# A change to a kernel

A Trainium2 kernel in raw Bass. Each change is traced through the code before it is run; then its result is given, and at the end why.

## The inputs

The reference program's inputs, by name, type and shape:

~~~text
L0_attn_x: float32 [8, 512, 128]
L0_attn_Wq: float32 [128, 128]
L0_attn_bq: float32 [128]
L0_attn_Wk: float32 [128, 128]
L0_attn_bk: float32 [128]
L0_attn_Wv: float32 [128, 128]
L0_attn_bv: float32 [128]
L0_attn_Wo: float32 [128, 128]
L0_attn_bo: float32 [128]
L0_attn_head_mask: float32 [16]
L0_ffn_Wfc_s: float32 [128, 512]
L0_ffn_bfc_s: float32 [512]
L0_ffn_Wproj_s: float32 [512, 128]
L0_ffn_bproj_s: float32 [128]
L0_ffn_Wr: float32 [128, 8]
L0_ffn_Wfc: float32 [8, 128, 512]
L0_ffn_bfc: float32 [8, 512]
L0_ffn_Wproj: float32 [8, 512, 128]
L0_ffn_bproj: float32 [8, 128]
~~~

## The kernel

This version passes the check below. Parts that the changes do not touch are left out, as marked.

~~~python
import struct
import concourse.bass as bass
from concourse import mybir
from contextlib import ExitStack
B, S, C = 8, 512, 128
H, D = 16, 8
J = 4
HG = H // J
P = 128
NT = S // P
PARTS = 3
PR = PARTS * D
# ... lines 13 to 15 left out
SH = 96
E, F = 8, 512
# ... lines 18 to 20 left out
TWO_MINUS_ONES = struct.unpack("f", struct.pack("I", 0xBF80BF80))[0]
# ... lines 22 to 25 left out
TH = TR // P
TILES = K2 * B * S // TR + E - 1
REGION = B * S + TR
ROW = C + 1
DEEP = 4
# ... lines 31 to 36 left out
def block_kernel(nc, x, WqT, WkT, WvT, WoT, bq, bk, bv, bo, head_mask, W1, b1, W2, b2, Wr, ident, iota8,
                 tri, region_at, row_ids, dump_ids, thresholds, tri8, tile_ids, tile_slots, region_row, out):
    f32, bf16, u32 = mybir.dt.float32, mybir.dt.bfloat16, mybir.dt.uint32
# ... lines 40 to 45 left out
    with ctx:
        def sb(name, shape, dt=f32):
            return ctx.enter_context(nc.sbuf_tensor(name, shape, dt))
        def sem(name):
            return ctx.enter_context(nc.semaphore(name))
        wq_sb, wk_sb, wv_sb = sb("wq_sb", [P, C]), sb("wk_sb", [P, C]), sb("wv_sb", [P, C])
        wo_sb = sb("wo_sb", [P, C])
        bq_sb, bk_sb = sb("bq_sb", [P, 1]), sb("bk_sb", [P, 1])
        bv_sb, bo_sb = sb("bv_sb", [P, C]), sb("bo_sb", [P, C])
        mask_sb = sb("mask_sb", [P, 1])
# ... lines 56 to 59 left out
        id_sb, id_bf = sb("id_sb", [P, P]), sb("id_bf", [P, P], bf16)
        iota_sb = sb("iota_sb", [P, E])
        neg_half, e_const = sb("neg_half", [P, B * NT]), sb("e_const", [P, B * NT])
        x_sb = sb("x_sb", [P, B * NT, C])
        stats = sb("stats", [P, B * NT, 6])
        mean, mean_d = sb("mean", [P, B * NT]), sb("mean_d", [P, B * NT])
        dev, mean_d2 = sb("dev", [P, B * NT]), sb("mean_d2", [P, B * NT])
        quarter, mean_d2q = sb("quarter", [P, NT]), sb("mean_d2q", [P, NT])
        neg_mean, neg_shift = sb("neg_mean", [P, NT]), sb("neg_shift", [P, NT])
# ... lines 69 to 74 stand in the diff
        v_all = sb("v_all", [P, B, NT, C])
        q_op = [sb(f"q_op{g}", [P, J, S], bf16) for g in range(HG)]
        k_op = [sb(f"k_op{g}", [P, J, S], bf16) for g in range(HG)]
        v_op = sb("v_op", [P, HG, NT, J, 32])
# ... lines 79 to 84 left out
        o_all = sb("o_all", [P, S // 32, HG, D])
# ... lines 86 to 89 left out
        top_i = sb("top_i", [P, NT, 8], u32)
# ... lines 91 to 93 left out
        dump_sb = sb("dump_sb", [P, K2 * E, TH, 1], u32)
        fill_sb = sb("fill_sb", [P, E, TH, ROW])
# ... lines 96 to 113 left out
        parts = probs.rearrange("p i j s -> p (i j s)").bitcast(bf16)[:, 0:DEEP * 2 * PARTS * S]
        parts = parts.rearrange("p (u w k s) -> p u w k s", u=DEEP, w=2, k=PARTS)
        at = [0]
        def place(rows, *shape):
# ... lines 118 to 138 left out
        ps = ctx.enter_context(nc.psum_tensor("ps", [P, 8, 512], f32))
        s_w1st, s_wom = sem("first_weights_loaded"), sem("wo_masked")
        s_apc = sem("projection_copied")
        s_wo, s_x, s_w, s_wffn = sem("wo_loaded"), [sem("x_loaded0"), sem("x_loaded1")], sem("weights_loaded"), sem("ffn_weights_loaded")
        s_const, s_idbf, s_pad = sem("constants_set"), sem("id_bf_set"), sem("padding_set")
        s_st, s_ve, s_rstd = sem("ln_steps"), sem("ln_var_eps"), sem("ln_rstd")
        s_xn, s_xnTp, s_xnT = sem("xn_ready"), sem("xnT_in_psum"), sem("xnT_ready")
        s_qp, s_kp, s_vp = sem("q_in_psum"), sem("k_in_psum"), sem("v_in_psum")
        s_qk32, s_hi, s_rest = sem("qk32_ready"), sem("first_parts_ready"), sem("rest_ready")
        s_mid, s_lo, s_v, s_scr = sem("second_parts_ready"), sem("third_parts_ready"), sem("v_stored"), [sem(f"scratch_stored{u}") for u in range(DEEP)]
# ... lines 149 to 153 left out
        s_vop, s_pv = sem("v_op_ready"), sem("pv_key_tiles_done")
# ... lines 155 to 158 left out
        s_fillrows, s_sl, s_yn, s_bn = sem("filling_rows_set"), sem("slot_sums"), sem("y_ready"), sem("ln2_begun")
# ... lines 160 to 163 left out
        s_put, s_fill, s_route = sem("slots_written"), sem("filling_written"), sem("routing_constants")
# ... lines 165 to 173 left out
        def wait(eng, s, n):
            if not (isinstance(n, int) and n <= 0):
                eng.wait_ge(s, n)
        def pairs(eng, body):
            with eng.Fori(0, B // 2 - 1) as it:
                body(it * 2, 0)
                body(it * 2 + 1, 1)
            body(B - 2, 0)
            body(B - 1, 1)
        def sequences(body):
            for b in range(B):
                body(b)
# ... lines 186 to 195 stand in the diff
        MX_STEP, YT_STEP = 7, 11
        AP_STEP = -10
        ROUTER_STEP, LOGITS_STEP = 0, 18
        ROUTER_PAIRS = (1, 2, 3, 4, 5)
        RANKS_AT, RANKS_STEP = 13, 31
        PUT_STEPS = (2, 5, 8, 11, 14, 17, 20, 23)
# ... lines 202 to 207 stand in the diff
            return J if isinstance(b, int) and b == B - 1 and hg >= HG - 2 else 2
        N_MAT = 4
        L2 = 9
        N_PAD = 5 + HG
        HALF_OUT = 16
# ... lines 213 to 215 left out
        ORDER = [("shared" if c == "s" else "routed", int(b)) for c, b in "r0 s4 r1 r4 s5 r5 r6 s6 r7 s7".split()]
        block = ctx.enter_context(nc.Block())
        @block.sync
        def _(sp):
            by_tile = x.rearrange("(n p) c -> p n c", p=P)
            first, others = TILE_PARTS
            sp.dma_start(x_sb[:, first, :], by_tile[:, first, :]).then_inc(s_x[0], 16)
            for dst, src in ((id_sb, ident), (wq_sb, WqT), (wk_sb, WkT)):
                sp.dma_start(dst[:, :], src).then_inc(s_w1st, 16)
            for dst, src in ((bq_sb, bq), (bk_sb, bk)):
                sp.dma_start(dst[:, :], src.rearrange("(c o) -> c o", o=1)).then_inc(s_w1st, 16)
            sp.dma_start(wv_sb[:, :], WvT).then_inc(s_w1st, 16)
            sp.dma_start(x_sb[:, others, :], by_tile[:, others, :]).then_inc(s_x[1], 16)
            for dst, src in ((bv_sb, bv), (bo_sb, bo)):
                sp.dma_start(dst[:, :], src.partition_broadcast(P)).then_inc(s_w, 16)
            sp.dma_start(iota_sb[:, :], iota8).then_inc(s_w, 16)
            sp.dma_start(mask_sb[:, :], head_mask.rearrange("(c o) -> c o", o=1)).then_inc(s_w, 16)
            sp.dma_start(wr_sb[:, :], Wr).then_inc(s_w, 16)
            for j in range(J):
                src = WoT.rearrange("(g j d) n -> j g d n", g=HG, j=J)[j]
                sp.dma_start(wo_sb[32 * j:32 * j + 32, :], src).then_inc(s_wo, 16)
            for dst, src in ((tri_f, tri), (reg_f, region_at), (thr_sb, thresholds), (tid_sb, tile_ids), (regr_sb, region_row), (tslot_sb, tile_slots)):
                sp.dma_start(dst[:, :], src).then_inc(s_route, 16)
            sp.dma_start(tri8_sb[:, :, :], tri8).then_inc(s_route, 16)
            sp.dma_start(ids_sb[:, :, :], row_ids.rearrange("(n p) k -> p n k", p=P)).then_inc(s_route, 16)
            sp.dma_start(dump_sb[:, :, :, :], dump_ids).then_inc(s_route, 16)
            def store_parts(b, u):
                sp.wait_ge(s_mid, 2 * b + 2)
# ... lines 244 to 246 left out
                sp.dma_start(to_q, parts[:, u, 0, :, :]).then_inc(s_scr[u], 16)
                sp.dma_start(to_k[:, 0:PARTS, :], parts[:, u, 1, :, :]).then_inc(s_scr[u], 16)
                sp.dma_start(to_k[:, PARTS:K_PARTS, :], parts[:, u, 1, 0:K_PARTS - PARTS, :]).then_inc(s_scr[u], 16)
            def load_group(b, hg):
                wait(sp, s_sb, (b * HG + hg - HG + 1) * (J * NT))
                for r in range(PARTS):
                    for scr, op, first in ((q_scr, q_op, 0), (k_scr, k_op, D * r)):
                        src = scr[b, :, :].rearrange("(x h) t -> x h t", h=H)[first:first + PR, J * hg:J * (hg + 1), :]
                        sp.dma_start(op[hg][PR * r:PR * (r + 1), :, :], src).then_inc(s_ld[hg], 16)
            def load_shift(b, hg):
                g = b * HG + hg
                sp.wait_ge(s_mxT, g + 1)
                for a in range(SHIFTS):
                    n = J * NT
                    sp.dma_start(q_op[hg][SH + a:SH + a + 1, :, :].rearrange("o j (n t) -> o (j n) t", t=P),
# ... lines 262 to 277 stand in the diff
                to = slots[E * REGION + TR * n:E * REGION + TR * (n + 1), :].rearrange("(h p) c -> p h c", p=P)
                sp.dma_start(to[:, :, 0:C], zero_sb[:, :, :]).then_inc(s_fill, 16)
                with nc.allow_non_contiguous_dma(reason="row numbers"):
                    sp.dma_start(to[:, :, C:ROW].bitcast(u32), dump_sb[:, E + n, :, :]).then_inc(s_fill, 16)
# ... lines 282 to 288 left out
            def feed(b):
                first, last = isinstance(b, int) and b == 0, isinstance(b, int) and b == B - 1
                for hg in range(HG):
                    if hg == 0:
                        load_group(b, HG - 1)
                    elif not last:
# ... lines 295 to 303 left out
            sp.wait_ge(s_fillrows, 1)
            pad_regs = [sp.alloc_register(f"pad{e}") for e in range(E)]
            sp.load(pad_regs, pad_row[0:1, :])
            for e in range(E):
                at = sp.snap(pad_regs[e], min_val=0, max_val=E * REGION - TR)
                sp.dma_start(slots[bass.ds(at, TR), :].rearrange("(h p) c -> p h c", p=P), fill_sb[:, e, :, :]).then_inc(s_fill, 16)
# ... lines 310 to 315 left out
            def load_tiles(it, n=RING):
                sp.load(row_regs, tab_row[0:1, bass.ds(it * RING, RING)])
                for u in range(n):
# ... lines 319 to 322 left out
                    sp.dma_start(y_tile[:, u, :, :], slots[bass.ds(at, TR), :].rearrange("(h p) c -> p h c", p=P)).then_inc(s_yl[u], 16)
# ... lines 324 to 334 left out
            for b in range(B):
# ... lines 336 to 341 left out
                sp.dma_start(out.rearrange("(n p) c -> p n c", p=P)[:, NT * b:NT * (b + 1), :],
                             x_sb[:, NT * b:NT * (b + 1), :]).then_inc(s_out, 16)
# ... lines 344 to 352 stand in the diff
                nc.gpsimd.tensor_tensor(rstd[:, some], var_eps[:, some], neg_half[:, some], ALU.pow).then_inc(s_rstd, 1)
            def third_parts(b):
                for w in range(2):
                    pool.wait_ge(s_mid, 2 * b + w + 1)
                    nc.gpsimd.tensor_tensor(parts[:, b % DEEP, w, 2, :], rest[:, b % 2, w, :], parts[:, b % DEEP, w, 1, :],
# ... lines 358 to 393 stand in the diff
                pool.wait_ge(s_st, (B // 2) * 7 + b + 1)
                wait(pool, s_yn, b)
                nc.gpsimd.tensor_tensor(mean_d[:, some], even[:, :, 1], odd[:, :, 1], ALU.subtract).then_inc(s_l2, 1)
                nc.gpsimd.tensor_tensor(mean[:, some], even[:, :, 1], odd[:, :, 1], ALU.add).then_inc(s_l2, 1)
                nc.gpsimd.tensor_tensor(dev[:, some], even[:, :, 2], odd[:, :, 2], ALU.add).then_inc(s_l2, 1)
                pool.wait_ge(s_l2, n + 3)
                nc.gpsimd.tensor_tensor(mean_d2[:, some], mean_d[:, some], mean_d[:, some], ALU.mult).then_inc(s_l2, 1)
                nc.gpsimd.tensor_scalar(neg_mean[:, :], mean[:, some], -0.5, None, ALU.mult).then_inc(s_l2, 1)
                nc.gpsimd.tensor_scalar(dev[:, some], dev[:, some], 1.0 / C, EPS, ALU.mult, ALU.add).then_inc(s_l2, 1)
                pool.wait_ge(s_l2, n + 6)
                nc.gpsimd.tensor_tensor(mean_d2q[:, :], mean_d2[:, some], quarter[:, :], ALU.mult).then_inc(s_l2, 1)
                pool.wait_ge(s_l2, n + 7)
                nc.gpsimd.tensor_tensor(var_eps[:, some], mean_d2q[:, :], dev[:, some], ALU.add).then_inc(s_l2, 1)
# ... lines 407 to 409 left out
                nc.gpsimd.tensor_tensor(neg_shift[:, :], neg_mean[:, :], rstd[:, some], ALU.mult).then_inc(s_scale, 1)
# ... lines 411 to 418 left out
            def max_split(g):
                m = mx[:, g % 2, :]
                pool.wait_ge(s_max, (g + 1) * (J * NT // 2))
                wait(pool, s_mxTp, g)
                nc.gpsimd.tensor_copy(mx_parts[:, 0:J * NT], m).then_inc(s_ms, 1)
                pool.wait_ge(s_ms, g + 1)
                nc.gpsimd.tensor_tensor(mx_parts[:, J * NT:2 * J * NT], m, mx_parts[:, 0:J * NT], ALU.subtract).then_inc(s_msp, 1)
            def y_row_ids(b):
                wait(pool, s_put, b * (16 * NC))
                nc.gpsimd.tensor_copy(y2[:, :, :, C].bitcast(u32), ids_sb[:, NT * b:NT * (b + 1), :]).then_inc(s_y, 1)
            def residual(b):
# ... lines 430 to 432 left out
                sl = x_sb[:, b * NT:(b + 1) * NT, :]
                nc.gpsimd.tensor_tensor(sl, sl, projected[:, :].rearrange("p (n c) -> p n c", c=C), ALU.add).then_inc(s_x2, 1)
            def count_rows(b):
                pool.wait_ge(s_ch, b + 1)
                nc.gpsimd.tensor_tensor(sum4[:, :, :], chosen[:, 0:NC // 2, :], chosen[:, NC // 2:NC, :], ALU.add).then_inc(s_sum, 1)
                nc.gpsimd.tensor_tensor(l_diff[:, b * NT:(b + 1) * NT], top8[:, :, 1], top8[:, :, 0], ALU.subtract).then_inc(s_gd, 1)
                pool.wait_ge(s_sum, 2 * b + 1)
                nc.gpsimd.tensor_tensor(sum2[:, :, :], sum4[:, 0:2, :], sum4[:, 2:4, :], ALU.add).then_inc(s_sum, 1)
                pool.wait_ge(s_sum, 2 * b + 2)
                pool.wait_ge(s_cn, (b + 1) * Q)
                nc.gpsimd.tensor_tensor(seq_n[:, :], sum2[:, 0, :], sum2[:, 1, :], ALU.add).then_inc(s_cn, 1)
            def find_slots(b):
                pool.wait_ge(s_cn, (b + 1) * Q + 1)
                pool.wait_ge(s_rk, b + 1)
                nc.gpsimd.tensor_tensor(run_bf[:, :], run_bf[:, :], seq_n[:, :], ALU.add).then_inc(s_cn, 1)
                pool.wait_ge(s_rkc, b + 1)
                nc.gpsimd.tensor_tensor(at_f[:, :, :], at_f[:, :, :], chosen[:, :, :], ALU.mult).then_inc(s_at, 1)
                pool.wait_ge(s_at, 4 * b + 1)
                nc.gpsimd.tensor_tensor(at4[:, :, :], at_f[:, :, 0:E // 2], at_f[:, :, E // 2:E], ALU.add).then_inc(s_at, 1)
                pool.wait_ge(s_at, 4 * b + 2)
                nc.gpsimd.tensor_tensor(at2[:, :, :], at4[:, :, 0:2], at4[:, :, 2:4], ALU.add).then_inc(s_at, 1)
                pool.wait_ge(s_at, 4 * b + 3)
                nc.gpsimd.tensor_tensor(slot_f[:, :], at2[:, :, 0], at2[:, :, 1], ALU.add).then_inc(s_at, 1)
                pool.wait_ge(s_at, 4 * b + 4)
                nc.gpsimd.tensor_copy(slot_u[:, :], slot_f[:, :]).then_inc(s_slot, 1)
            def put_rows(b, i, k):
                if i == 0 and k == 0:
                    pool.wait_ge(s_y, b + 1)
                    pool.wait_ge(s_slot, b + 1)
# ... lines 462 to 486 stand in the diff
                        max_split(g + 2)
                    if n == NC - 1 and b > 0:
# ... lines 489 to 492 left out
                max_split(g + 3)
# ... lines 494 to 497 left out
                if not last:
                    gather_v(b + 1, 0)
                    gather_v(b + 1, 1)
                    max_split(g + 4)
# ... lines 502 to 512 left out
            nc.gpsimd.tensor_tensor(l_exp[:, :], e_const[:, :], l_diff[:, :], ALU.pow).then_inc(s_ge, 1)
# ... lines 514 to 519 left out
            with pool.Fori(0, TILES // TQ) as it:
                for v in range(TQ):
                    put_results(it * TQ + v, v)
# ... lines 523 to 526 left out
            for n, b in enumerate(BY_POOL):
                some, r = slice(NT * b, NT * (b + 1)), r_seq[b]
                gates = top_p[:, :, some].rearrange("p k n -> p n k").unsqueeze(3).to_broadcast([P, NT, K2, C])
                pool.wait_ge(s_rl[b], 16)
                nc.gpsimd.tensor_tensor(r, r, gates, ALU.mult).then_inc(s_partp, 1)
                pool.wait_ge(s_partp, 2 * n + 1)
                nc.gpsimd.tensor_tensor(r[:, :, 0, :], r[:, :, 0, :], r[:, :, 1, :], ALU.add).then_inc(s_partp, 1)
                pool.wait_ge(s_partp, 2 * n + 2)
                nc.gpsimd.tensor_tensor(x_sb[:, some, :], x_sb[:, some, :], r[:, :, 0, :], ALU.add).then_inc(s_finp, 1)
# ... lines 536 to 569 stand in the diff
                    wait(act, s_put, b * (16 * NC))
                    wait(act, s_yTp, b)
                    act.sem_inc(s_nb, 1)
                last = nc.scalar.activation(y2[:, i, :, 0:C], x_sb[:, e_tile(b, i), :].unsqueeze(1).to_broadcast([P, K2, C]),
                                            ACT.Identity, bias=neg_shift[:, i:i + 1], scale=rstd[:, i:i + 1])
                if i == NT - 1:
                    last.then_inc(s_yn, 1)
            def copy_yT(b):
                act.wait_ge(s_yTp, b + 1)
                act.wait_ge(s_vop, (b + 1) * HG)
                nc.scalar.activation(yT[:, b, :], ps[:, BK_M, :], ACT.Copy).then_inc(s_yT, 1)
            def copy_logits(b):
                act.wait_ge(s_lgp, b + 1)
                wait(act, s_rt, b * R)
                nc.scalar.activation(logits[:, :, :], ps[:, BK_M, 0:NT * E].rearrange("p (n e) -> p n e", e=E), ACT.Copy).then_inc(s_lgc, 1)
            def copy_ranks(b):
                act.wait_ge(s_rk, b + 1)
                wait(act, s_slot, b)
                nc.scalar.activation(at_f[:, :, :], ps[:, BK_M, 0:NC * E].rearrange("p (c e) -> p c e", e=E), ACT.Copy).then_inc(s_rkc, 1)
            def copy_projection(b):
                act.wait_ge(s_ap, b + 1)
                wait(act, s_x2, b)
                nc.scalar.activation(projected[:, :], ps[:, BK_M, :], ACT.Copy).then_inc(s_apc, 1)
            def max_out(b, hg):
                g = b * HG + hg
                act.wait_ge(s_mxTp, g + 1)
                if hg >= 2:
                    act.wait_ge(s_sh[hg - 2], (b + 1) * (16 * SHIFTS))
                else:
# ... lines 599 to 604 stand in the diff
                    g = b * HG + hg
                    for i in range(NT):
                        wait(act, s_pv, (g - 1) * NT + i + 1)
                        for j in range(J):
                            n = g * (J * NT) + i * J + j
                            act.wait_ge(s_sb, n + 1)
                            nc.scalar.activation(probs[:, i, j, :], ps[:, BK_S + j % key_banks(b, hg), :],
                                                 ACT.Exp, scale=float(D) ** -0.5).then_inc(s_exp, 1)
                            if i * J + j == MX_STEP:
                                if hg < HG - 1:
                                    max_out(b, hg + 1)
                                elif not last_b:
# ... lines 617 to 629 left out
            def gelus(b):
                par = b % 2
                for c in range(FC):
# ... lines 633 to 635 left out
                    nc.scalar.activation(hid[:, par, c, :], ps[:, UP0 + c, :], ACT.Gelu_apprx_tanh,
                                         bias=b1_sb[:, E, c:c + 1]).then_inc(s_gelu, 1)
# ... lines 638 to 644 left out
            def tile_gelus(t, v):
                par = v % 2
                act.wait_ge(s_w1c, t + 1)
                for c in range(FC):
# ... lines 649 to 652 left out
                    nc.scalar.activation(hid_tile[:, par, c, :], ps[:, BK_TU + 2 * par + c // 2, TR * (c % 2):TR * (c % 2 + 1)],
                                         ACT.Gelu_apprx_tanh, bias=b1_cur[:, v, c:c + 1]).then_inc(s_th, 1)
            for u in range(RING):
                tile_gelus(u, u % TQ)
            with act.Fori(1, TILES // RING) as it:
                for u in range(RING):
                    tile_gelus(it * RING + u, u % TQ)
            for t in range(TILES // RING * RING, TILES):
                tile_gelus(t, t % TQ)
            act.wait_ge(s_tdn, TILES)
            for b in range(EARLY, B):
                gelus(b)
# ... lines 665 to 670 stand in the diff
                    dve.wait_ge(steps, at)
                    nc.vector.tensor_tensor(mean_d[:, some], even[:, :, 1], odd[:, :, 1], ALU.subtract).then_inc(steps, 1)
                    nc.vector.tensor_tensor(mean[:, some], even[:, :, 1], odd[:, :, 1], ALU.add).then_inc(steps, 1)
                    nc.vector.tensor_tensor(dev[:, some], even[:, :, 2], odd[:, :, 2], ALU.add).then_inc(steps, 1)
                elif part == 1:
                    dve.wait_ge(steps, at + 3)
                    nc.vector.tensor_tensor(mean_d2[:, some], mean_d[:, some], mean_d[:, some], ALU.mult).then_inc(steps, 1)
                    nc.vector.tensor_scalar(mean[:, some], mean[:, some], 0.5, None, ALU.mult).then_inc(steps, 1)
                    nc.vector.tensor_scalar(dev[:, some], dev[:, some], 1.0 / C, EPS, ALU.mult, ALU.add).then_inc(steps, 1)
                else:
                    dve.wait_ge(steps, at + 6)
                    nc.vector.scalar_tensor_tensor(out=var_eps[:, some], in0=mean_d2[:, some], scalar=0.25, in1=dev[:, some],
                                                   op0=ALU.mult, op1=ALU.add).then_inc(s_ve, 1)
            def ln1(n):
                some = slice(2 * NT * n, 2 * NT * (n + 1))
                if n < 2:
                    dve.wait_ge(s_x[n], 16)
                for t in range(some.start, some.stop):
                    last = nc.vector.bn_stats(stats[:, t, :], x_sb[:, t, :])
                last.then_inc(s_st, 1)
                for part in range(3):
                    moments(some, s_st, 7 * n + 1, part)
            def normalise(b, par):
                dve.wait_ge(s_rstd, b // 2 + 1)
                wait(dve, s_xnTp, b - 1)
                for i in range(NT):
                    t = e_tile(b, i)
# ... lines 698 to 734 stand in the diff
                if p == 0:
                    wait(dve, s_msp, g - 1)
                bank = BK_A + 2 * (p % 2)
                nc.vector.reduce_max(mx[:, slot % 2, 2 * p:2 * p + 2], ps[:, bank:bank + 2, :], AX.X).then_inc(s_max, 1)
            def out_norm(b, pair, step):
                n = b * (HG // 2) + pair
# ... lines 741 to 745 left out
                elif step == 1:
                    dve.wait_ge(s_ot, n + 1)
                    nc.vector.reciprocal(o_rec[:, :, :], both[:, :, :, 0]).then_inc(s_orec, 1)
                elif step == 2:
# ... lines 750 to 752 left out
                    nc.vector.tensor_tensor(o_all[:, :, 2 * pair:2 * pair + 2, :], both[:, :, :, 1:1 + D],
                                            o_rec[:, :, :].unsqueeze(3).to_broadcast([P, S // 32, 2, D]),
                                            ALU.mult).then_inc(s_onrm, 1)
# ... lines 756 to 759 left out
            def residual(b):
                dve.wait_ge(s_xbo, B)
                dve.wait_ge(s_ap, b + 1)
                sl = x_sb[:, b * NT:(b + 1) * NT, :]
                nc.vector.tensor_tensor(sl, ps[:, BK_M, :].rearrange("p (n c) -> p n c", c=C), sl, ALU.add).then_inc(s_x2, 1)
# ... lines 765 to 798 left out
            def slot_step(b, step):
                if step == 0:
                    dve.wait_ge(s_rk, b + 1)
                    nc.vector.tensor_tensor(at_f[:, :, :], ps[:, BK_M, 0:NC * E].rearrange("p (c e) -> p c e", e=E),
                                            chosen[:, :, :], ALU.mult).then_inc(s_sl, 1)
# ... lines 804 to 807 left out
            def count_step(b, step):
                if step == 0:
                    dve.wait_ge(s_ch, b + 1)
                    dve.wait_ge(s_cn, (b + 1) * Q)
                    nc.vector.reduce_sum(seq_n[:, :], chosen[:, :, :].rearrange("p c e -> p e c"), AX.X).then_inc(s_cn, 1)
                else:
# ... lines 814 to 823 stand in the diff
            nc.vector.memset(ones_bf[:, :], 1.0).then_inc(s_tab, 1)
            nc.vector.memset(tab_e[:, :], 0).then_inc(s_tab, 1)
            nc.vector.memset(run_bf[:, :], 0.0).then_inc(s_cn, Q)
            dve.wait_ge(s_tab, N_MAT)
            dve.wait_ge(s_cn, Q)
            def attend(b):
                first, last = isinstance(b, int) and b == 0, isinstance(b, int) and b == B - 1
                for hg in range(HG):
                    g = b * HG + hg
                    ahead = not last or hg < HG - 2
                    for p in range(PAIRS):
                        if ahead:
                            row_max(g + 2, p, hg)
                        if 3 <= p < 7 and hg == 2:
                            out_norm(b, 0, p - 3)
                        elif 3 <= p < 7 and hg == 0 and not first:
# ... lines 840 to 854 left out
            nc.vector.tensor_tensor(l_diff[:, (B - 1) * NT:B * NT], top8[:, :, 1], top8[:, :, 0], ALU.subtract).then_inc(s_gd, 1)
            def add_shared(b):
                dve.wait_ge(s_dn, b + 1)
                sl = x_sb[:, NT * b:NT * (b + 1), :]
                nc.vector.tensor_tensor(sl, ps[:, DN0 + b % 2, :].rearrange("p (n c) -> p n c", c=C), sl, ALU.add).then_inc(s_mix, 1)
# ... lines 860 to 946 left out
            nc.vector.tensor_scalar(l_sum[:, :], l_exp[:, :], 1.0, None, ALU.add).then_inc(s_gate, 1)
# ... lines 948 to 950 left out
            nc.vector.tensor_tensor(top_p[:, 1, :], l_exp[:, :], top_p[:, 0, :], ALU.mult).then_inc(s_gate, 1)
            dve.wait_ge(s_gate, 3)
            def combine(b, n):
# ... lines 954 to 956 left out
                for k in range(K2):
                    if k:
                        dve.wait_ge(s_part, n + 1)
                    for t in range(NT * b, NT * (b + 1)):
                        last = nc.vector.scalar_tensor_tensor(
                            out=x_sb[:, t, :], in0=r_seq[b][:, t % NT, k, :], scalar=top_p[:, k, t:t + 1],
                            in1=x_sb[:, t, :], op0=ALU.mult, op1=ALU.add)
# ... lines 964 to 969 left out
                        dve.wait_ge(s_fin, BY_DVE.index(b) + 1)
                    add_shared(b)
# ... lines 972 to 1004 stand in the diff
                    pe.wait_ge(s_ld[hg], (b + 1) * (16 * N_LD))
                if a % 2 == 0:
                    wait(pe, s_max, (b * HG + hg) * (J * NT // 2) + a // 2 - 1)
                for c in QUARTERS:
                    last = nc.tensor.matmul(ps[c, BK_A + a % 4, :], q_op[hg][0:SH, j, P * i + c.start:P * i + c.stop],
                                            k_op[hg][0:SH, j, :], start=True, stop=True)
                if a % 2:
                    last.then_inc(s_sa, 1)
            def key_scores(b, hg, i, j):
# ... lines 1014 to 1018 left out
                elif i > 0 or hg == HG - 1:
# ... lines 1020 to 1029 left out
            def pv(b, hg, i, half):
                g = b * HG + hg
                cols = slice(S // 2 * half, S // 2 * (half + 1))
                if half == 0:
                    pe.wait_ge(s_exp, g * (J * NT) + (i + 1) * J)
                    if i == 0:
                        if hg % 2 == 0:
                            wait(pe, s_ot, g // 2)
                        pe.wait_ge(s_vop, g + 1)
# ... lines 1039 to 1044 left out
            def max_rows(b, hg):
                g = b * HG + hg
                pe.wait_ge(s_msp, g + 1)
                wait(pe, s_mxT, g)
                if hg == 2:
                    wait(pe, s_apc, b)
                if hg == 0 and not (isinstance(b, int) and b < 2):
                    pe.wait_ge(s_lgc, b - 1)
                if hg == 1 and not (isinstance(b, int) and b < 2):
                    pe.wait_ge(s_rkc, b - 1)
                nc.tensor.matmul(ps[0:SHIFTS * J * NT, BK_M, 0:P], mx_parts[:, 0:SHIFTS * J * NT], id_bf[:, :],
                                 start=True, stop=True).then_inc(s_mxTp, 1)
            def project_out(b, i):
                if i == 0:
                    pe.wait_ge(s_wom, 1)
# ... lines 1060 to 1085 left out
            def ranks(b):
                pe.wait_ge(s_ch, b + 1)
                pe.wait_ge(s_cn, (b + 1) * Q)
                last_mx = NG if isinstance(b, int) and b >= B - 2 else (b + 2) * HG + 1
# ... lines 1090 to 1094 left out
                    nc.tensor.matmul(ps[:, BK_M, E * d:n], ones_bf[:, :],
                                     chosen[:, 0:NC - d, :].rearrange("p c e -> p (c e)"), start=False, stop=False)
                every = ps[:, BK_M, 0:n].rearrange("p (c e) -> p c e", e=E)
# ... lines 1098 to 1112 stand in the diff
                for hg in range(HG):
                    for s in range(J * NT):
                        key_scores(b, hg, s // J, s % J)
                        for a in ROW_TILES[s % J]:
                            if hg < HG - 2:
                                row_scores(b, hg + 2, s // J * J + a)
                            elif not last_b:
                                row_scores(b + 1, hg - 2, s // J * J + a)
                        if s == MX_STEP:
                            if hg < HG - 1:
                                max_rows(b, hg + 1)
                            elif not last_b:
                                max_rows(b + 1, 0)
# ... lines 1126 to 1183 left out
            def tile_T(it, u):
                t = it * RING + u
                par = u % 2
# ... lines 1187 to 1191 left out
            def tile_up(t, v):
                par = v % 2
# ... lines 1194 to 1202 left out
            def tile_down(t, v):
                par = v % 2
# ... lines 1205 to 1276 left out
~~~

## The check

Each version is built for the chip and then run in the instruction-level simulator with its race detector on. The run must end, and the outputs must be finite and agree with the reference within bounds. A version can fail by a data race, a semaphore race, a deadlock, NaN or inf, wrong values, a read of memory that it has not written, or a refusal by the build. The simulator fills memory that was never written with NaN and refuses most reads of bytes that still belong to an earlier tile.

## Change 1, to the kernel above

~~~diff
--- before.py
+++ after.py
@@ -69,6 +69,7 @@
         var_eps, rstd = sb("var_eps", [P, B * NT]), sb("rstd", [P, B * NT])
         xn = sb("xn", [P, 2, NT, C])
         xnT = sb("xnT", [P, 2, S])
+        warm = sb("warm", [P, 1])
         qk32 = sb("qk32", [P, 2, 2, S])
         rest = sb("rest", [P, 2, 2, S])
         route_sb = sb("route_sb", [P, NT * K2 * ROW + E * B * S // TR + E * E + K2 * TABLE * E])
@@ -186,10 +187,11 @@
         N_W1ST, N_W = 6, 5
         TILE_PARTS = (slice(0, 2 * NT), slice(2 * NT, B * NT))
         N_WFFN = 2 * NE + 2
-        N_SCR = 3
+        N_SCR, N_CONST = 3, 3 * HG
         N_ROUTE = 9
         N_LD = 6
-        XNT_ACT = (1, 2, 3)
+        ROWS_FROM, ROWS_EACH, MX_AT = 3, ((2,), (1, 1, 1), (1, 1, 1), (1, 1, 1), (1, 1, 1)), 10
+        BK_X = 0
         UP0, DN0 = 0, 4
         BK_TT, BK_TU, BK_TD = 0, 2, 6
         BK_S, BK_A, BK_O, BK_M = 0, 2, 6, 7
@@ -202,6 +204,15 @@
         ROW_TILES = ((0, 1), (), (2, 3), ())
         PV_SLOTS = ((11, 12, 13, 15, 17, 19, 21, 23), (9, 11, 13, 15, 17, 19, 21, 23))
         R, Q = 4, 2
+        def q_bank(b):
+            return 2 + b % 2 if b < ROWS_FROM else 1
+        def k_bank(b):
+            return 4 + b % 2 if b < ROWS_FROM else 6
+        def first_rows(b, place):
+            if b < ROWS_FROM or place >= len(ROWS_EACH[b - ROWS_FROM]):
+                return range(0)
+            n = sum(sum(each) for each in ROWS_EACH[:b - ROWS_FROM]) + sum(ROWS_EACH[b - ROWS_FROM][:place])
+            return range(n, n + ROWS_EACH[b - ROWS_FROM][place])
         def e_tile(b, i):
             return b * NT + i
         def key_banks(b, hg):
@@ -262,16 +273,16 @@
                                  mxT[n * a:n * (a + 1), hg % 2, :]).then_inc(s_sh[hg], 16)
             for b in range(B):
                 store_parts(b, b % DEEP)
-                if b == DEEP - 1:
-                    sp.wait_ge(s_const, 3 * HG)
+                if b == 0:
+                    sp.wait_ge(s_const, N_CONST)
                     sp.wait_ge(s_scr[0], 16 * N_SCR)
                     load_group(0, 0)
-                elif b == DEEP + 1:
-                    load_group(0, 1)
-            load_group(0, 2)
+                elif b < 3:
+                    load_group(0, b)
+                elif b == B - 2:
+                    load_shift(0, 0)
             for u in range(DEEP):
                 sp.wait_ge(s_scr[u], (B // DEEP) * (16 * N_SCR))
-            load_shift(0, 0)
             sp.wait_ge(s_route, 16 * N_ROUTE)
             sp.wait_ge(s_pad, N_PAD)
             for n in range(E):
@@ -344,9 +355,6 @@
             sp.wait_ge(s_out, 16 * B)
         @block.gpsimd
         def _(pool):
-            def zero_scores(hg):
-                for op in (q_op, k_op):
-                    nc.gpsimd.memset(op[hg][:, :, :].bitcast(f32), 0.0).then_inc(s_const, 1)
             def ln1_rstd(n):
                 some = slice(2 * NT * n, 2 * NT * (n + 1))
                 pool.wait_ge(s_ve, n + 1)
@@ -358,36 +366,27 @@
                                             ALU.subtract).then_inc(s_lo, 1)
             nc.gpsimd.memset(neg_half[:, :], -0.5).then_inc(s_pad, 1)
             for hg in range(HG - 1):
-                zero_scores(hg)
+                nc.gpsimd.memset(q_op[hg][:, :, :].bitcast(f32), 0.0).then_inc(s_const, 1)
+                nc.gpsimd.memset(k_op[hg][0:SH, :, :].bitcast(f32), 0.0).then_inc(s_const, 1)
             pool.wait_ge(s_pad, 1)
-            pool.wait_ge(s_const, 2 * (HG - 1))
             ln1_rstd(0)
-            zero_scores(HG - 1)
+            pool.wait_ge(s_xn, 2)
             nc.gpsimd.memset(v_op[:, :, :, :, :], 0.0).then_inc(s_pad, 1)
             ln1_rstd(1)
-            pool.wait_ge(s_const, 2 * HG)
-            pool.wait_ge(s_pad, 2)
-            pool.wait_ge(s_rstd, 2)
-            for hg in range(HG):
-                nc.gpsimd.memset(k_op[hg][SH:P, :, :].bitcast(f32), TWO_MINUS_ONES).then_inc(s_const, 1)
-            pool.wait_ge(s_const, 3 * HG)
+            third_parts(0)
             ln1_rstd(2)
-            third_parts(0)
             third_parts(1)
             ln1_rstd(3)
+            pool.wait_ge(s_pad, 2)
             for hg in range(HG):
                 nc.gpsimd.memset(v_op[:, hg, :, :, HALF_OUT * (hg % 2):HALF_OUT * (hg % 2) + 1], 1.0).then_inc(s_pad, 1)
-            nc.gpsimd.memset(fill_sb[:, :, :, 0:C], 0.0).then_inc(s_pad, 1)
-            nc.gpsimd.memset(e_const[:, :], 2.718281828459045).then_inc(s_pad, 1)
-            nc.gpsimd.memset(quarter[:, :], 0.25).then_inc(s_pad, 1)
-            pool.wait_ge(s_pad, N_PAD)
-            for b in range(2, B):
+            for b in range(2, B - 2):
                 third_parts(b)
-            pool.wait_ge(s_v, B)
             def gather_v(b, hg):
                 wait(pool, s_pv, NT * (b * HG + hg - HG + 1))
                 src = v_all[:, b, :, J * D * hg:J * D * (hg + 1)].rearrange("p n (j d) -> p n j d", j=J)
-                nc.gpsimd.tensor_copy(v_op[:, hg, :, :, HALF_OUT * (hg % 2) + 1:HALF_OUT * (hg % 2) + 1 + D], src).then_inc(s_vop, 1)
+                bias = bv_sb[:, J * D * hg:J * D * (hg + 1)].rearrange("p (j d) -> p j d", j=J).unsqueeze(1).to_broadcast([P, NT, J, D])
+                nc.gpsimd.tensor_tensor(v_op[:, hg, :, :, HALF_OUT * (hg % 2) + 1:HALF_OUT * (hg % 2) + 1 + D], src, bias, ALU.add).then_inc(s_vop, 1)
             def ln2_scales(b):
                 some, n = slice(0, NT), b * L2
                 even, odd = stats[:, some, 0:3], stats[:, some, 3:6]
@@ -462,25 +461,39 @@
                     pool.sem_inc(s_go, 1)
                 nc.gpsimd.indirect_dma_start(slots, bass.IndirectOffsetOnAxis(slot_u[:, K2 * i + k:K2 * i + k + 1], 0),
                                              y2[:, i, k, :], None).then_inc(s_put, 16)
+            max_split(0)
+            for b in range(B - 2, B):
+                third_parts(b)
+            pool.wait_ge(s_v, B)
+            pool.wait_ge(s_w, 16 * N_W)
+            pool.wait_ge(s_pad, 2 + HG)
             gather_v(0, 0)
             gather_v(0, 1)
-            max_split(0)
-            pool.wait_ge(s_wo, 16 * J)
-            pool.wait_ge(s_w, 16 * N_W)
-            nc.gpsimd.tensor_scalar(wo_sb[:, :], wo_sb[:, :], mask_sb[:, 0:1], None, ALU.mult).then_inc(s_wom, 1)
-            pool.wait_ge(s_xn, B)
-            with pool.Fori(0, B) as b:
-                sl = x_sb[:, bass.ds(b * NT, NT), :]
+            def add_bias(b):
+                if b == 0:
+                    pool.wait_ge(s_xn, B)
+                sl = x_sb[:, b * NT:(b + 1) * NT, :]
                 nc.gpsimd.tensor_tensor(sl, sl, bo_sb[:, :].unsqueeze(1).to_broadcast([P, NT, C]), ALU.add).then_inc(s_xbo, 1)
-            pool.wait_ge(s_route, 16 * N_ROUTE)
-            nc.gpsimd.tensor_copy(fill_sb[:, :, :, C:ROW].bitcast(u32), dump_sb[:, 0:E, :, :]).then_inc(s_fillrows, 1)
+            def prepare_tables():
+                nc.gpsimd.memset(fill_sb[:, :, :, 0:C], 0.0).then_inc(s_pad, 1)
+                nc.gpsimd.memset(e_const[:, :], 2.718281828459045).then_inc(s_pad, 1)
+                nc.gpsimd.memset(quarter[:, :], 0.25).then_inc(s_pad, 1)
+                pool.wait_ge(s_pad, N_PAD)
+                pool.wait_ge(s_wo, 16 * J)
+                nc.gpsimd.tensor_scalar(wo_sb[:, :], wo_sb[:, :], mask_sb[:, 0:1], None, ALU.mult).then_inc(s_wom, 1)
+                pool.wait_ge(s_route, 16 * N_ROUTE)
+                nc.gpsimd.tensor_copy(fill_sb[:, :, :, C:ROW].bitcast(u32), dump_sb[:, 0:E, :, :]).then_inc(s_fillrows, 1)
             def route_step(b, n):
                 pool.wait_ge(s_exp, b * HG * J * NT + PUT_STEPS[n] + 1)
                 put_rows(b - 2, n // K2, n % K2)
             def gather_and_route(b):
                 g, last = b * HG, b == B - 1
                 max_split(g + 1)
+                if b == 0:
+                    prepare_tables()
                 for n in range(NC):
+                    if b == 0:
+                        add_bias(n)
                     if n == NC // 2:
                         gather_v(b, 2)
                     if PUT_STEPS[n] > J * NT > PUT_STEPS[n - 1]:
@@ -536,34 +549,31 @@
         @block.scalar
         def _(act):
             act.wait_ge(s_w1st, 16 * N_W1ST)
-            def copy_xnT(b, par):
+            nc.scalar.activation(warm[:, :], bq_sb[:, :], ACT.Exp)
+            def copy_xnT(b):
                 act.wait_ge(s_xnTp, b + 1)
                 wait(act, s_vp, b - 1)
-                nc.scalar.activation(xnT[:, par, :], ps[:, par, :], ACT.Copy).then_inc(s_xnT, 1)
-            def first_parts(b, par, u, it):
-                for w, (ready, bias) in enumerate(((s_qp, bq_sb), (s_kp, bk_sb))):
-                    act.wait_ge(ready, b + 1)
-                    wait(act, s_rest, 2 * (b - 2) + w + 1)
-                    nc.scalar.activation(qk32[:, par, w, :], ps[:, 2 + 2 * w + par, :], ACT.Identity,
-                                         bias=bias[:, 0:1]).then_inc(s_qk32, 1)
-                    act.wait_ge(s_qk32, 2 * b + w + 1)
-                    wait(act, s_scr[u], it * (16 * N_SCR))
-                    nc.scalar.activation(parts[:, u, w, 0, :], qk32[:, par, w, :], ACT.Copy).then_inc(s_hi, 1)
-            def second_parts(b, par, u):
-                for w in range(2):
-                    act.wait_ge(s_rest, 2 * b + w + 1)
-                    nc.scalar.activation(parts[:, u, w, 1, :], rest[:, par, w, :], ACT.Copy).then_inc(s_mid, 1)
-            def split(b, par, u, it):
-                first_parts(b, par, u, it)
-                if b + 1 in XNT_ACT:
-                    copy_xnT(b + 1, 1 - par)
-                if not (isinstance(b, int) and b == 0):
-                    second_parts(b - 1, 1 - par, (u - 1) % DEEP)
-            for u in range(DEEP):
-                split(u, u % 2, u, 0)
-            for u in range(DEEP):
-                split(B - DEEP + u, u % 2, u, 1)
-            second_parts(B - 1, 1, DEEP - 1)
+                nc.scalar.activation(xnT[:, b % 2, :], ps[:, BK_X, :], ACT.Copy).then_inc(s_xnT, 1)
+            def first_part(b, w):
+                ready, bias, bank = ((s_qp, bq_sb, q_bank(b)), (s_kp, bk_sb, k_bank(b)))[w]
+                act.wait_ge(ready, b + 1)
+                wait(act, s_scr[b % DEEP], b // DEEP * (16 * N_SCR))
+                nc.scalar.activation(parts[:, b % DEEP, w, 0, :], ps[:, bank, :], ACT.Identity, bias=bias[:, 0:1]).then_inc(s_hi, 1)
+            def second_part(b, w):
+                act.wait_ge(s_rest, 2 * b + w + 1)
+                nc.scalar.activation(parts[:, b % DEEP, w, 1, :], rest[:, b % 2, w, :], ACT.Copy).then_inc(s_mid, 1)
+            def store_v(b):
+                act.wait_ge(s_vp, b + 1)
+                nc.scalar.activation(v_all[:, b, :, :], ps[:, BK_X, :].rearrange("p (n c) -> p n c", c=C), ACT.Copy).then_inc(s_v, 1)
+            copy_xnT(0)
+            for b in range(B):
+                first_part(b, 0)
+                if b + 1 < B:
+                    copy_xnT(b + 1)
+                first_part(b, 1)
+                store_v(b)
+                second_part(b, 0)
+                second_part(b, 1)
             def ln2_normalise(b, i):
                 if i == 0:
                     act.wait_ge(s_scale, b + 1)
@@ -599,6 +609,8 @@
                     wait(act, s_sh[hg + 2], b * (16 * SHIFTS))
                 nc.scalar.activation(mxT[:, hg % 2, :], ps[0:SHIFTS * J * NT, BK_M, 0:P], ACT.Copy).then_inc(s_mxT, 1)
             max_out(0, 0)
+            for u in range(DEEP):
+                act.wait_ge(s_scr[u], (B // DEEP) * (16 * N_SCR))
             def exps(b):
                 first, last_b = isinstance(b, int) and b == 0, isinstance(b, int) and b == B - 1
                 for hg in range(HG):
@@ -665,6 +677,10 @@
         @block.vector
         def _(dve):
             nc.vector.memset(mx_parts[:, :], 0.0).then_inc(s_idbf, 1)
+            for hg in range(HG):
+                nc.vector.memset(k_op[hg][SH:P, :, :].bitcast(f32), TWO_MINUS_ONES).then_inc(s_const, 1)
+            nc.vector.memset(q_op[HG - 1][:, :, :].bitcast(f32), 0.0).then_inc(s_const, 1)
+            nc.vector.memset(k_op[HG - 1][0:SH, :, :].bitcast(f32), 0.0).then_inc(s_const, 1)
             def moments(some, steps, at, part):
                 even, odd = stats[:, some, 0:3], stats[:, some, 3:6]
                 if part == 0:
@@ -698,37 +714,12 @@
                     last = nc.vector.tensor_scalar(xn[:, par, i, :], x_sb[:, t, :], mean[:, t:t + 1], rstd[:, t:t + 1],
                                                    ALU.subtract, ALU.mult)
                 last.then_inc(s_xn, 1)
-            def copy_xnT(b, par):
-                dve.wait_ge(s_xnTp, b + 1)
-                wait(dve, s_vp, b - 1)
-                nc.vector.tensor_copy(xnT[:, par, :], ps[:, par, :]).then_inc(s_xnT, 1)
-            def store_v(b, par):
-                dve.wait_ge(s_vp, b + 1)
-                nc.vector.tensor_tensor(v_all[:, b, :, :], ps[:, 6 + par, :].rearrange("p (n c) -> p n c", c=C),
-                                        bv_sb[:, :].unsqueeze(1).to_broadcast([P, NT, C]), ALU.add).then_inc(s_v, 1)
             def take_rest(b, w):
+                bias, bank = ((bq_sb, q_bank(b)), (bk_sb, k_bank(b)))[w]
                 dve.wait_ge(s_hi, 2 * b + w + 1)
                 wait(dve, s_lo, 2 * (b - 2) + w + 1)
-                nc.vector.tensor_tensor(rest[:, b % 2, w, :], qk32[:, b % 2, w, :], parts[:, b % DEEP, w, 0, :],
-                                        ALU.subtract).then_inc(s_rest, 1)
-            ln1(0)
-            normalise(0, 0)
-            normalise(1, 1)
-            copy_xnT(0, 0)
-            ln1(1)
-            for b in range(B):
-                if b + 1 < B and b + 1 not in XNT_ACT:
-                    copy_xnT(b + 1, 1 - b % 2)
-                if b in (0, 2):
-                    ln1(2 + b // 2)
-                if b + 2 < B:
-                    normalise(b + 2, b % 2)
-                take_rest(b, 0)
-                take_rest(b, 1)
-                if b == 0:
-                    dve.wait_ge(s_w, 16 * N_W)
-                    nc.vector.tensor_copy(id_bf[:, :], id_sb[:, :]).then_inc(s_idbf, 1)
-                store_v(b, b % 2)
+                nc.vector.scalar_tensor_tensor(out=rest[:, b % 2, w, :], in0=ps[:, bank, :], scalar=bias[:, 0:1],
+                                               in1=parts[:, b % DEEP, w, 0, :], op0=ALU.add, op1=ALU.subtract).then_inc(s_rest, 1)
             PAIRS = J * NT // 2
             def row_max(g, p, slot):
                 dve.wait_ge(s_sa, g * PAIRS + p + 1)
@@ -814,10 +805,30 @@
                     dve.wait_ge(s_cn, (b + 1) * Q + 1)
                     dve.wait_ge(s_sl, 1)
                     nc.vector.tensor_tensor(run_bf[:, :], run_bf[:, :], seq_n[:, :], ALU.add).then_inc(s_cn, 1)
-            for p in range(PAIRS):
-                row_max(0, p, 0)
-            for p in range(PAIRS):
-                row_max(1, p, 1)
+            def first_max(b, place):
+                for n in first_rows(b, place):
+                    row_max(n // PAIRS, n % PAIRS, n // PAIRS)
+            dve.wait_ge(s_w1st, 16 * N_W1ST)
+            ln1(0)
+            normalise(0, 0)
+            normalise(1, 1)
+            ln1(1)
+            for b in range(B):
+                if b in (0, 1):
+                    ln1(2 + b)
+                if b == 2:
+                    dve.wait_ge(s_w, 16 * N_W)
+                    nc.vector.tensor_copy(id_bf[:, :], id_sb[:, :]).then_inc(s_idbf, 1)
+                if len(first_rows(b, 1)):
+                    first_max(b, 0)
+                take_rest(b, 0)
+                first_max(b, 1)
+                take_rest(b, 1)
+                if b + 2 < B:
+                    normalise(b + 2, b % 2)
+                first_max(b, 2 if len(first_rows(b, 1)) else 0)
+            for n in range(sum(sum(each) for each in ROWS_EACH), 2 * PAIRS):
+                row_max(n // PAIRS, n % PAIRS, n // PAIRS)
             dve.wait_ge(s_route, 16 * N_ROUTE)
             nc.vector.tensor_copy(tri_bf[:, :], tri_f[:, :]).then_inc(s_tab, 1)
             nc.vector.tensor_copy(reg_bf[:, :], reg_f[:, :]).then_inc(s_tab, 1)
@@ -972,33 +983,28 @@
         @block.tensor
         def _(pe):
             pe.wait_ge(s_w1st, 16 * N_W1ST)
-            def transpose_x(b, par):
+            def transpose_x(b):
                 pe.wait_ge(s_xn, b + 1)
-                wait(pe, s_xnT, b - 1)
-                for i in range(NT):
-                    last = nc.tensor.transpose(ps[:, par, P * i:P * (i + 1)], xn[:, par, i, :], id_sb[:, :])
-                last.then_inc(s_xnTp, 1)
-            def project(b, par):
-                pe.wait_ge(s_xnT, b + 1)
-                wait(pe, s_qk32, 2 * (b - 1))
-                nc.tensor.matmul(ps[:, 2 + par, :], wq_sb[:, :], xnT[:, par, :], start=True, stop=True).then_inc(s_qp, 1)
-                nc.tensor.matmul(ps[:, 4 + par, :], wk_sb[:, :], xnT[:, par, :], start=True, stop=True).then_inc(s_kp, 1)
-                if not (isinstance(b, int) and b == B - 1):
-                    transpose_x(b + 1, 1 - par)
                 wait(pe, s_v, b - 1)
                 for i in range(NT):
-                    last = nc.tensor.matmul(ps[:, 6 + par, C * i:C * (i + 1)], xnT[:, par, P * i:P * (i + 1)], wv_sb[:, :],
+                    last = nc.tensor.transpose(ps[:, BK_X, P * i:P * (i + 1)], xn[:, b % 2, i, :], id_sb[:, :])
+                last.then_inc(s_xnTp, 1)
+            def project(b, w):
+                bank, weights, done = ((q_bank(b), wq_sb, s_qp), (k_bank(b), wk_sb, s_kp))[w]
+                if w == 0:
+                    pe.wait_ge(s_xnT, b + 1)
+                if b == 2 or b > ROWS_FROM:
+                    pe.wait_ge(s_rest, 2 * (b - 1 if b > ROWS_FROM else 0) + w + 1)
+                nc.tensor.matmul(ps[:, bank, :], weights[:, :], xnT[:, b % 2, :], start=True, stop=True).then_inc(done, 1)
+            def project_v(b):
+                if b + 1 < B:
+                    pe.wait_ge(s_xnT, b + 2)
+                else:
+                    pe.wait_ge(s_v, b)
+                for i in range(NT):
+                    last = nc.tensor.matmul(ps[:, BK_X, C * i:C * (i + 1)], xnT[:, b % 2, P * i:P * (i + 1)], wv_sb[:, :],
                                             start=True, stop=True)
                 last.then_inc(s_vp, 1)
-            transpose_x(0, 0)
-            project(0, 0)
-            project(1, 1)
-            with pe.Fori(1, B // 2 - 1) as it:
-                project(it * 2, 0)
-                project(it * 2 + 1, 1)
-            project(B - 2, 0)
-            project(B - 1, 1)
-            pe.wait_ge(s_qk32, 2 * B)
             def row_scores(b, hg, a):
                 j, i = a // NT, a % NT
                 if a == 0:
@@ -1098,15 +1104,32 @@
                 nc.tensor.matmul(every, ones_bf[:, :], run_bf[:, :].unsqueeze(1).to_broadcast([P, NC, E]), start=False, stop=False)
                 nc.tensor.matmul(every, ones_bf[:, :], reg_bf[:, :].unsqueeze(1).to_broadcast([P, NC, E]),
                                  start=False, stop=True).then_inc(s_rk, 1)
-            for hg in range(2):
-                for a in range(J * NT):
-                    row_scores(0, hg, a)
-                    if hg == 1 and a == 7:
-                        pe.wait_ge(s_xnT, B)
-                        pe.wait_ge(s_v, B)
-                        pe.wait_ge(s_w, 16 * N_W)
-                        pe.wait_ge(s_idbf, 2)
-                        max_rows(0, 0)
+            def first_scores(pair):
+                if pair == 0:
+                    pe.wait_ge(s_rest, 2 * ROWS_FROM)
+                for a in (2 * pair, 2 * pair + 1):
+                    row_scores(0, a // (J * NT), a % (J * NT))
+                if pair == MX_AT:
+                    pe.wait_ge(s_idbf, 2)
+                    max_rows(0, 0)
+            transpose_x(0)
+            for b in range(B):
+                project(b, 0)
+                if b + 1 < B:
+                    transpose_x(b + 1)
+                if len(first_rows(b, 1)):
+                    for n in first_rows(b, 0):
+                        first_scores(n)
+                project(b, 1)
+                for n in first_rows(b, 1):
+                    first_scores(n)
+                project_v(b)
+                for n in first_rows(b, 2 if len(first_rows(b, 1)) else 0):
+                    first_scores(n)
+            for n in range(sum(sum(each) for each in ROWS_EACH), J * NT):
+                first_scores(n)
+            pe.wait_ge(s_v, B)
+            pe.wait_ge(s_rest, 2 * B)
             pe.wait_ge(s_tab, N_MAT)
             def attend(b):
                 first, last_b = isinstance(b, int) and b == 0, isinstance(b, int) and b == B - 1
~~~

### Trace

1. Hunks in order.
- SBUF gains `warm` [P,1].
- Constants: `N_CONST` = 12, the `ROWS_*` schedule, `MX_AT`, `BK_X` = 0, `q_bank`, `k_bank`, `first_rows`.
- SP: groups 0, 1, 2 load after stores 0, 1, 2; `load_shift(0, 0)` moves inside b = 6.
- Pool: memsets split, waits dropped, `third_parts` reordered, `gather_v` adds `bv_sb`, `add_bias` and `prepare_tables` move into `gather_and_route(0)`.
- ACT: `warm`, `first_part` straight from PSUM, all `copy_xnT` and `store_v`, new `s_scr` waits before `exps`.
- DVE: six `s_const` memsets, `take_rest` from PSUM, row maxima interleaved.
- PE: new projection banks, first scores interleaved, waits on `s_w` and `s_xnT` removed.

2. Constants and padding. Do the counts match? Pool gives 2·3 = 6 to `s_const`; DVE gives 4 + 2 = 6. SP waits for 12, the whole total, so no subset can meet it. Pool writes `k_op[hg][0:SH]` and DVE `[SH:P]`, disjoint partitions; group 3 is all DVE. The DVE immediate is fp32, so 0xBF80BF80 survives. SP issues its first load after that wait, and PE reads after `s_ld`. `s_pad`: 1, 2, then 6 = 2+HG, then 9 = N_PAD. Closed.

3. Bank 0, shared by transposes and V. `transpose_x(0)` writes it and `copy_xnT(0)` reads it. `project(0, 0)` waits `s_xnT` ≥ 1, so `transpose_x(1)` is ordered behind that read. `project_v(0)` waits `s_xnT` ≥ 2. `transpose_x(2)` waits `s_v` ≥ 1, the end of `store_v(0)`. Middle trip b=4: `transpose_x(5)` needs `s_v` ≥ 4, `project_v(4)` needs `s_xnT` ≥ 6. Last: `project_v(7)` waits `s_v` ≥ 7. Every rewrite follows the previous read. xnT: `copy_xnT(b)` overwrites half b%2 after `s_vp` ≥ b-1, which covers `project_v(b-2)`, issued after that sequence's q and k matmuls. The Trainium skill's TensorE page says MATMULs complete in program order.

4. Q and K banks. b=0: 2 and 4; b=1: 3 and 5; b=2: 2 and 4 after `s_rest` ≥ 1 and 2. b=3: banks 1 and 6, untouched until then. b=4 waits `s_rest` ≥ 7 and 8; b=7 waits 13 and 14. Does `s_rest` cover the ACT read too? `take_rest` first does `dve.wait_ge(s_hi, 2 * b + w + 1)`, so ACT and DVE never read the bank together, and PE follows both.

5. Scores in banks 2 to 5 during projection. Pair 0 waits `s_rest` ≥ 6, i.e. `take_rest(2, 1)`, so all uses of banks 2 to 5 are over. Later q and k sit in 1 and 6. Pair n reuses the banks of pair n-2 and waits `s_max` ≥ n-1. Pairs by b: 0,1; 2–4; 5–7; 8–10; 11–13; the tail 14,15. The DVE uses the same list. Pair 8 is group 1, a=0, bank 2; `row_max(1, 0, 1)` reads bank 2. Match.

6. Cycle in b=4? DVE takes pair 2 before `take_rest(4, 0)`. PE reaches pair 2 after `project(4, 0)` (`s_rest` 7, `s_xnT` 5) and `transpose_x(5)` (`s_xn` 6, `s_v` 4). `normalise(5)`, `copy_xnT(4)` and `store_v(3)` all stand in iteration 3. `project(4, 1)` needs 8, from iteration 3. The next maximum, pair 3, follows that project on PE and `take_rest(4, 0)` on DVE, which needs only `s_hi` 9. No cycle; b=7 has the same form.

7. Pool in the prologue. `third_parts(0)` needs `s_mid` 2, from `take_rest(0)`, which needs no later rstd. `normalise(2)` needs `s_rstd` 2, issued before `third_parts(0)`. `normalise(4)` needs 3, and `ln1_rstd(2)` follows `third_parts(0)`. `normalise(6)` needs 4, after `third_parts(1)`. `take_rest(7, 1)` needs `s_lo` 12, `third_parts(5)`, before `max_split(0)`. That split needs `s_max` 8, pair 7, at b=5. Then `max_rows(0, 0)` at pair 10 in b=6 gets `s_msp` 1, and `s_idbf` 2 came at b=2. Bank 7 had no earlier user. Closed.

8. SP blocking at b=6. `load_shift(0, 0)` waits `s_mxT` ≥ 1, from `max_out(0, 0)` after all of ACT's loop. ACT's b=7 waits `s_scr[3]` ≥ 48, store 3, already issued; it needs no store 7. Once `mxT` is out, SP stores 7, and only then does ACT need `s_scr` ≥ 96, placed after `max_out`. Ordered without a cycle. SP's later `s_pad` ≥ 9 waits for `prepare_tables`, behind `max_split(1)`: 16 maxima and `s_mxTp` 1, which need groups 0 and 1 only, already loaded.

9. `parts` alias `probs`. Slot 0 at b=4: ACT waits `s_scr[0]` ≥ 48; its second parts follow in ACT order, and Pool's third parts follow `s_mid`. Store 4 needs `s_mid` 10, so it cannot supply the 48. Does `exps` overwrite parts still being stored? ACT waits the full 96 on each of the four slots first. `rest[b%2]` is rewritten after `s_lo` for b-2, which follows that sequence's `s_mid`. Closed.

10. Removed waits. PE no longer waits `s_w`, yet may need `wr_sb`. It waits `s_idbf` ≥ 2, and DVE signals that after `s_w` ≥ 80: ordered. DVE reads `bq_sb` after its new `s_w1st` wait. Before attention PE waits `s_v` ≥ 8 and `s_rest` ≥ 16, freeing banks 0, 1 and 6.

11. Operands and values. `take_rest` has one PSUM tensor, one SBUF tensor and a [P,1] fp32 scalar; the PSUM page allows one PSUM tensor input on VectorE. It computes (raw + bias) − high part, the same residual. `gather_v` touches SBUF only, three free dims [4,4,8]; `bv_sb` is read after `s_w` ≥ 80 and V's bias is added exactly once per gather. `warm` reads loaded `bq_sb`.

12. `add_bias`: eight calls for B = 8 over `range(NC)`, where the eight `PUT_STEPS` give NC. Its `s_xn` ≥ 8 wait puts every normalise read of `x_sb` before the writes. DVE `residual` waits `s_xbo` ≥ 8. `prepare_tables` waits `s_wo` and `s_route`, issued at SP's start, and `quarter` and `e_const` are used later on Pool, behind N_PAD.

13. Left out: where `mx` and `zero_sb` live, and the body of `place`. Whether an earlier `mx` write meets an alias cannot be settled from the printed lines. `warm` adds little space.

14. No fault was found. The riskiest new access is the first scores writing banks 2 to 5 amid projection, closed by `pe.wait_ge(s_rest, 2 * ROWS_FROM)`; `exps` over live `parts`, behind the early shift load, is closed by ACT's four `s_scr` waits. The forecast is a pass, with the unseen aliases as remaining doubt.

Verdict before the run: it passes the check (chance of passing: 86 in 100).

### Result

The version passed the check.

## Why change 1 passed

A near version failed with a data race:

~~~text
PsumBankConflict: PSUM bank conflict (core 0): PE WRITE(ps) and the earlier Activation READ(ps) both use PSUM bank 0, partitions 0-31, and nothing orders them: the earlier instruction is Activation instruction #42 and engine PE is only synchronized with Activation instructions through #41.
Prior Instruction I-1882 : ACT Activation wait:S[v_in_psum]>=7 out=[dt.float32@v_all_set+3072:[[4096, 128], [1, 512]]] in=[dt.float32@ps_set:[[4096, 128], [1, 512]], 0, 1, 0] func=ActivationFunctionType.Copy  update:S[v_stored]++1
[cut]
~~~

From that version to this one:

~~~diff
--- before.py
+++ after.py
@@ -1000,4 +1000,6 @@
                 if b + 1 < B:
                     pe.wait_ge(s_xnT, b + 2)
+                else:
+                    pe.wait_ge(s_v, b)
                 for i in range(NT):
                     last = nc.tensor.matmul(ps[:, BK_X, C * i:C * (i + 1)], xnT[:, b % 2, P * i:P * (i + 1)], wv_sb[:, :],
~~~

The change puts transposes and V projections into one bank, `BK_X` = 0. It could most easily break at b = 7, where no `transpose_x(8)` exists to carry a wait on `s_v`. Before writing bank 0, PE must know that `store_v(6)` has read it; `pe.wait_ge(s_v, b)`, here `s_v` ≥ 7, ensures that.

The near version lacks that `else` branch. Its message names an Activation read with `v_in_psum` ≥ 7 and output offset 3072 = 6·512, which is `store_v(6)`. The PE writer is not identified by id, but is likely the first matmul of `project_v(7)`. The remaining PE waits fall just short: `project(7, 0)` needs `s_xnT` ≥ 8 from `copy_xnT(7)`, and `project(7, 1)` needs `s_rest` ≥ 14, which implies only `first_part(6, 1)`. Counting `warm` as Activation instruction 1, `first_part(6, 1)` is #41 and `store_v(6)` is #42, as the message says.

For b < 7, `transpose_x(b + 1)` waits `s_v` ≥ b, and `project_v(b)` waits for the copy of that transpose. The deciding rule is in the message and on the Trainium skill's PSUM page: two engines must be ordered on one bank and quadrant. That page says an overlap on trn2 raises `PSUM_COLLISION`. The near version was not run on a chip.

The trace in hindsight. The forecast was right. Step 3 decided it: it walked bank 0 to the last trip and closed it with "`project_v(7)` waits `s_v` ≥ 7", the wait the near version lacks. Step 14 ranked the banks 2 to 5 handover as riskiest instead. Step 6 is false in saying `take_rest(4, 0)` "needs only `s_hi` 9": it also waits `s_lo` ≥ 2·(4−2)+0+1 = 5, from `third_parts(2)`, whose inputs come from sequence 2, so no cycle follows. Step 12 infers NC from the eight `PUT_STEPS`; its definition is left out. The pass settles, for the simulator, step 13's doubt about aliases of `mx` and `zero_sb`.

To carry over. When a change makes several uses share one PSUM bank, list the wait before every write, and check the last trip separately where a skipped instruction, here `transpose_x`, carried the wait for the previous reader.
